# A change to a kernel

A Trainium2 kernel in raw Bass. Each change is traced through the code before it is run; then its result is given, and at the end why.

## The inputs

From the reference program:

~~~python
kernel_name = 'mk_decoder_postln_d1_seqx_r8_991e30'
~~~

The reference program's inputs, by name, type and shape:

~~~text
x: float32 [64, 128, 128]
ctx_768: float32 [64, 77, 96]
mask_BxS2_bf1: bool [64, 77]
L0_attn_W_qkv: float32 [128, 384]
L0_attn_b_qkv: float32 [384]
L0_attn_W_proj: float32 [128, 128]
L0_attn_b_proj: float32 [128]
L0_xattn_Wq: float32 [128, 128]
L0_xattn_Wk: float32 [96, 128]
L0_xattn_Wv: float32 [96, 128]
L0_xattn_Wo: float32 [128, 128]
L0_ffn_phi_w: float32 [2048, 128]
L0_ffn_phi_b: float32 [2048]
L0_ffn_expert_w: float32 [64, 128, 128]
L0_ffn_expert_b: float32 [64, 128]
~~~

## The kernel

This version passes the check below. Parts that the changes do not touch are left out, as marked.

~~~python
from contextlib import ExitStack
import numpy as np
import concourse.bass as bass
from concourse import mybir
ALU = mybir.AluOpType
ACT = mybir.ActivationFunctionType
X = mybir.AxisListType.X
F32 = mybir.dt.float32
F32R = mybir.dt.float32r
F16 = mybir.dt.float16
BF16 = mybir.dt.bfloat16
U8 = mybir.dt.uint8
B, S, D = 64, 128, 128
# ... lines 14 to 17 left out
EXPERTS, SLOTS = 64, 32
# ... lines 19 to 32 left out
def reach(eng, sem, value):
    if not isinstance(value, int) or value > 0:
        eng.wait_ge(sem, value)
class Store:
    def __init__(self, nc, ctx, stage):
        self.nc, self.ctx, self.stage = nc, ctx, stage
    def sb(self, name, shape, dt=F32):
        return self.ctx.enter_context(self.nc.sbuf_tensor(f"{self.stage}_{name}", shape, dt))
    def ps(self, name, shape, dt=F32):
        return self.ctx.enter_context(self.nc.psum_tensor(f"{self.stage}_{name}", shape, dt))
    def sem(self, name):
        return self.ctx.enter_context(self.nc.semaphore(f"{self.stage}_{name}"))
def setup(nc, io, w):
    with ExitStack() as ctx:
        st = Store(nc, ctx, "setup")
# ... lines 48 to 56 left out
        loaded, cross_loaded, rep, folded, evac = (
            st.sem(n) for n in ("loaded", "cross_loaded", "rep", "folded", "evac"))
        block = ctx.enter_context(nc.Block())
# ... lines 60 to 62 left out
        @block.sync
        def _(sync):
            for dst, src in loads:
                sync.dma_start(dst[:], src).then_inc(loaded, 16)
            sync.dma_start(w.mask[:], io["mask"]).then_inc(w.mask_loaded, 16)
        @block.scalar
        def _(act):
            for dst, src in cross_loads:
                act.dma_start(dst[:], src).then_inc(cross_loaded, 16)
            act.wait_ge(rep, 1)
            act.activation(warm[:], ones[:, 0:1], ACT.Exp)
        @block.vector
        def _(dve):
            dve.memset(ones[:], 1.0).then_inc(rep, 1)
            dve.memset(w.neg_half[:], -0.5)
            dve.memset(w.eps[:], EPS)
            dve.wait_ge(loaded, 16 * len(loads))
            dve.wait_ge(rep, 1)
            for n, c in enumerate((0, 2)):
                dve.tensor_scalar(brep[:, n, :], ones[:], bqkv[:, c:c + 1], None, ALU.mult).then_inc(rep, 1)
            dve.tensor_copy(w.ident16[:], w.ident)
            dve.tensor_scalar(w.neg_ident[:], w.ident, -1.0, None, ALU.mult)
            dve.wait_ge(cross_loaded, 16 * len(cross_loads))
            dve.tensor_scalar(w.xqs[:], w.xq[:], SCALE, None, ALU.mult)
            dve.wait_ge(folded, 1)
            dve.tensor_copy(w.m[:], pa[:, 0:128])
            dve.tensor_copy(w.w2a[:, 0:128], pa[:, 128:256])
            dve.tensor_copy(w.cvec[:], pb[:, 0:1])
# ... lines 91 to 96 stand in the diff
            pe.wait_ge(rep, 3)
            pe.matmul(pa[:, 0:128], wT[:, 0, :], wT[:, 1, :], start=True, stop=True)
            pe.matmul(pa[:, 128:256], wT[:, 2, :], wproj[:], start=True, stop=True)
            pe.matmul(pb[:, 0:1], wT[:, 1, :], bqkv[:, 0:1], start=True, stop=True)
            pe.matmul(pb[:, 1:2], wT[:, 0, :], bqkv[:, 1:2], start=True, stop=True)
            pe.matmul(pb[:, 2:3], brep[:, 0, :], bqkv[:, 1:2], start=True, stop=True)
            pe.matmul(pb[:, 128:256], brep[:, 1, :], wproj[:], start=True, stop=False)
            pe.matmul(pb[:, 128:256], ones[0:1, :], bproj[:], start=False, stop=True).then_inc(folded, 1)
def attention(nc, io, w):
    GB = 4
    GROUPS = B // GB
    x_in = io["x"].rearrange("(q b s) d -> q s b d", q=4, s=S)
    with ExitStack() as ctx:
        st = Store(nc, ctx, "attn")
# ... lines 111 to 117 left out
        mx = st.sb("mx", [128, GB])
# ... lines 119 to 125 left out
        mv = [st.sb(f"mv{i}", [128, GB, 2]) for i in range(2)]
        veps = st.sb("veps", [128, GB])
        rstd = [st.sb(f"rstd{i}", [128, GB]) for i in range(2)]
# ... lines 129 to 133 left out
        xT_loaded = [st.sem("xT_loaded0"), st.sem("xT_loaded1")]
        x_loaded = [st.sem(f"x_loaded{q}") for q in range(4)]
        (u_made, v_made, s_made, uT_ready, v_ready, rb_ready, a_ready, f_ready, p_ready, pT_made, pT_ready,
         o_made, mv_ready, rstd_ready, shift_ready, x1_ready, x1T_made, x1T_kept, low_ready, band_done, f2_done,
         mx_done, y_chain, pool_chain) = (
            st.sem(n) for n in ("u_made", "v_made", "s_made", "uT_ready", "v_ready", "rb_ready", "a_ready",
                                "f_ready", "p_ready", "pT_made", "pT_ready", "o_made", "mv_ready",
                                "rstd_ready", "shift_ready", "x1_ready", "x1T_made", "x1T_kept", "low_ready",
                                "band_done", "f2_done", "mx_done", "y_chain", "pool_chain"))
        fill_made = st.sem("fill_made")
        block = ctx.enter_context(nc.Block())
        def residual(g):
            return slice(g * 512, (g + 1) * 512)
        def groups(k, lag):
            return [k - lag] if 0 <= k - lag < GROUPS else []
        STEPS = range(GROUPS + 5)
        @block.gpsimd
        def _(pool):
# ... lines 152 to 157 stand in the diff
                    pool.tensor_tensor(band[4][:], band[1][:], band[2][:], ALU.add).then_inc(low_ready, 1)
                for g in groups(k, 3):
                    pool.wait_ge(mv_ready, g + 1)
                    pool.tensor_tensor(veps[:], mv[g % 2][:, :, 1], w.eps[:, 0:GB], ALU.add).then_inc(pool_chain, 1)
                    pool.wait_ge(pool_chain, g + 1)
                    reach(pool, x1_ready, g - 1)
                    pool.tensor_tensor(rstd[g % 2][:], veps[:], w.neg_half[:, 0:GB], ALU.pow).then_inc(rstd_ready, 1)
        @block.sync
        def _(sync):
            for g in range(GROUPS):
                reach(sync, s_made, g - 1)
                sync.dma_start(xTg[g % 2][:], io["xT"][:, residual(g)]).then_inc(xT_loaded[g % 2], 16)
                if g == 1:
                    sync.wait_ge(fill_made, 1)
                    sync.dma_start(w.fill_by_batch, w.fills[:]).then_inc(w.fill_stored, 16)
            for r in range(3):
                sync.dma_start(w.cg[r][:], io["ctxT"][:, r * 2 * JP:(r + 1) * 2 * JP]).then_inc(w.c_loaded[r], 16)
        @block.tensor
        def _(pe):
# ... lines 177 to 217 left out
        def _(act):
            for k in STEPS:
# ... lines 220 to 229 left out
                for g in groups(k, 2):
                    act.wait_ge(pT_made, g + 1)
                    reach(act, o_made, g - 1)
                    act.copy(pT[g % 2][:], psT[:]).then_inc(pT_ready, 1)
                for g in groups(k, 5):
                    act.wait_ge(x1T_made, g + 1)
                    act.copy(w.x1T[:, residual(g)], psX[:]).then_inc(x1T_kept, 1)
# ... lines 237 to 254 left out
        def _(dve):
            dve.wait_ge(w.mask_loaded, 16)
            dve.memset(w.fills[:, J:JP], -FILL)
            dve.tensor_scalar(w.fills[:, 0:J], w.mask[:], 1.0, FILL, ALU.subtract, ALU.mult).then_inc(fill_made, 1)
            for k in STEPS:
                for g in groups(k, 1):
# ... lines 261 to 265 left out
                    dve.tensor_scalar(band[2][:], av, T_01, -0.4, ALU.is_lt, ALU.mult).then_inc(band_done, 1)
                for g in groups(k, 0):
                    dve.wait_ge(v_made, g + 1)
                    reach(dve, a_ready, g)
                    dve.tensor_scalar(rb[:].rearrange("p (i b) -> p i b", i=2), V[:, :, :, 128], w.beta[:], SCALE,
                                      ALU.add, ALU.mult).then_inc(rb_ready, 1)
# ... lines 272 to 275 left out
                for g in groups(k, 3):
# ... lines 277 to 298 left out
                    ins.then_inc(mv_ready, 1)
                for g in groups(k, 1):
# ... lines 301 to 308 left out
                    dve.tensor_tensor(f2[g % 2][:], band[5][:], av, ALU.mult).then_inc(f2_done, 1)
# ... lines 310 to 312 left out
                for g in groups(k, 3):
                    dve.wait_ge(rstd_ready, g + 1)
                    reach(dve, x1_ready, g - 1)
                    dve.scalar_tensor_tensor(out=shift[g % 2][:], in0=mv[g % 2][:, :, 0], scalar=-1.0,
                                             in1=rstd[g % 2][:], op0=ALU.mult, op1=ALU.mult).then_inc(shift_ready, 1)
                for g in groups(k, 1):
                    dve.wait_ge(mx_done, g + 1)
                    dve.tensor_scalar(nb[g % 2][:], mx[:], -0.5, None, ALU.mult).then_inc(f_ready, 1)
def attend_context(nc, io, w):
# ... lines 322 to 324 left out
    with ExitStack() as ctx:
        st = Store(nc, ctx, "cross")
# ... lines 327 to 332 left out
        mx = [st.sb(f"mx{i}", [128, 128], F32R) for i in range(2)]
# ... lines 334 to 336 left out
        rs = st.sb("rs", [128, 128])
        oT = [st.sb(f"oT{i}", [128, 128]) for i in range(2)]
        y = [st.sb(f"y{i}", [128, 128]) for i in range(2)]
        stats = st.sb("stats", [128, 6])
# ... lines 341 to 347 stand in the diff
        psP = banks[0:J]
        psW = banks[:].rearrange("d i q t -> d (i q t)")
        psO = st.ps("O", [128, 2, 128])
        psM = st.ps("M", [128, 512])
        QUERY, KEY = slice(0, 256), slice(256, WIDE)
        stored = st.sem("stored")
        packed = [st.sem("packed0"), st.sem("packed1")]
        qk_made, high_ready, low_ready, kd_ready, v_made, vd_ready = (
            st.sem(n) for n in ("qk_made", "high_ready", "low_ready", "kd_ready", "v_made", "vd_ready"))
# ... lines 357 to 364 stand in the diff
        block = ctx.enter_context(nc.Block())
        PACKS = 6 * 16
        STEPS = range(-4, B + 4)
        def is_batch(n):
            return 0 <= n < B
# ... lines 370 to 375 left out
        def tokens(n):
            return slice(n * 128, n * 128 + 128)
        @block.sync
        def _(sync):
            def load_context(r):
                sync.wait_ge(v_made, r - 2)
                sync.dma_start(cg[r % 3][:], io["ctxT"][:, r * 2 * JP:(r + 1) * 2 * JP]).then_inc(c_loaded[r % 3], 16)
            sync.wait_ge(pack_set, 2)
            sync.wait_ge(w.fill_stored, 16)
            for r in range(PAIRS):
                if 3 <= r + 1 < PAIRS:
                    load_context(r + 1)
                if r == 4:
                    sync.dma_start(w.phi[:], io["phi"].rearrange("(c r) d -> r c d", r=128)).then_inc(w.phi_loaded, 16)
                    sync.dma_start(w.bias[:], io["phi_b"]).then_inc(w.phi_loaded, 16)
                sync.wait_ge(low_ready, r + 1)
                sync.dma_start(halves[r % 2].rearrange("h p c -> p h c"), qk[:].bitcast(F32))\
                    .then_inc(stored, 16)
                sync.wait_ge(stored, 16 * (r + 1))
                reach(sync, t_made, 2 * r - 2)
                own = pack[r % 2][:].bitcast(F32)
                fill = w.fill[r:r + 1].unsqueeze(1).to_broadcast([4, 4, 2 * JP])
                sync.dma_start(own[3:128:32, :, KEY], fill).then_inc(packed[r % 2], 16)
                high, low = (halves[r % 2, i].rearrange("(e q) c -> e q c", q=4) for i in range(2))
                for j, cols, src in ((0, slice(0, WIDE), high), (1, QUERY, low), (1, KEY, high), (2, QUERY, high),
                                     (2, KEY, low)):
                    sync.dma_start(own[j:128:4, :, cols], src[:, :, cols]).then_inc(packed[r % 2], 16)
        @block.tensor
        def _(pe):
            held = []
            def take_bank(reader, count):
                for sem, value in held:
                    pe.wait_ge(sem, value)
                held[:] = [(reader, count)]
            def queries_keys(r):
                take_bank(low_ready, r + 1)
                pe.wait_ge(c_loaded[r % 3], 16 * (r // 3 + 1))
                pe.matmul(psM[:, QUERY], w.xqs[:], w.x1T[:, r * 256:(r + 1) * 256], start=True, stop=True)
                pe.matmul(psM[:, KEY], w.xk[:], cg[r % 3][:], start=True, stop=True).then_inc(qk_made, 1)
            def own_values(r):
                take_bank(vd_ready, r + 1)
                for b in range(2):
                    ins = pe.matmul(psM[0:J, b * 128:(b + 1) * 128], cg[r % 3][:, b * JP:b * JP + J], w.xv[:],
                                    start=True, stop=True)
                ins.then_inc(v_made, 1)
            def turn_max(n):
                pe.wait_ge(mx_ready, 2 * n + 2)
                take_bank(mT_ready, n + 1)
                pe.matmul(psM[:, 0:128], mx[n % 2][:], w.neg_ident[:], start=True, stop=True).then_inc(m_made, 1)
            def project(n):
                pe.wait_ge(oT_ready, n + 1)
# ... lines 427 to 435 stand in the diff
                    pe.wait_ge(packed[r % 2], PACKS * (r // 2 + 1))
                pe.wait_ge(kd_ready, 2 * n + half + 1)
                reach(pe, mx_ready, 2 * n + half)
                for i in range(2):
# ... lines 440 to 443 left out
            def turned_scores(n):
                r, b = n // 2, n % 2
                reach(pe, e_ready, n)
                for q in range(4):
                    for i in range(4):
                        row = pack[r % 2][32 * i:32 * i + 32, q, :]
                        pe.matmul(psP[:, i, q, :], row[:, 256 + b * JP:256 + b * JP + J], row[:, b * 128:b * 128 + 128],
                                  start=(q == 0), stop=False, skip_group_check=True)
            def shift(n):
                pe.wait_ge(mT_ready, n + 1)
                for q in range(4):
                    for i in range(4):
                        gr = slice(32 * i, 32 * i + 32)
                        ins = pe.matmul(psP[:, i, q, :], pick[gr, q, 0:J], mT[gr, :], start=False, stop=True,
                                        skip_group_check=True)
                ins.then_inc(t_made, 1)
            def values(n, part):
                if part == 0:
                    pe.wait_ge(vd_ready, n // 2 + 1)
                    pe.wait_ge(e_ready, n + 1)
# ... lines 464 to 468 left out
            def sums(n, part):
                for i in range(2 * part, 2 * part + 2):
                    for q in range(4):
                        ins = pe.matmul(psO[32 * q:32 * q + 32, 1, :], od[:, 32 * i:32 * i + 32], pT[n % 2][:, i, q, :],
                                        start=(i == 0), stop=(i == 3), skip_group_check=True)
                if part == 1:
                    ins.then_inc(av_made, 1)
            def turn_weights(c):
                pe.wait_ge(diff_done, c + 1)
                pe.wait_ge(e_ready, B)
                for p in range(4 * c, 4 * c + 4):
                    ins = pe.transpose(psW[:, p * 128:(p + 1) * 128], w.diff[:, p, :], w.ident)
                ins.then_inc(w_made, 1)
            for n in STEPS:
# ... lines 483 to 486 left out
                if is_batch(n):
# ... lines 488 to 492 left out
                if is_batch(n - 2):
                    values(n - 2, 0)
                if is_batch(n):
                    scores(n, 1)
                if is_batch(n - 2):
                    values(n - 2, 1)
                if is_batch(n - 3):
# ... lines 500 to 510 stand in the diff
                    shift(n)
                if n == B:
                    turn_weights(0)
# ... lines 514 to 517 left out
        @block.scalar
        def _(act):
            def exponentials(n, half):
# ... lines 521 to 525 left out
                if half == 1:
                    ins.then_inc(e_ready, 1)
            def weights_high(c):
                b = slice(c * 512, (c + 1) * 512)
                act.wait_ge(w_made, c + 1)
                act.copy(w.w1h[:, b], psW[:, b]).then_inc(wh_done, 1)
            for n in STEPS:
# ... lines 533 to 540 left out
                if is_batch(n - 1):
                    exponentials(n - 1, 0)
                for r in projected(n):
                    act.wait_ge(qk_made, r + 1)
                    reach(act, stored, 16 * r)
                    act.copy(qk[:, 0, :], psM[:, 0:WIDE]).then_inc(high_ready, 1)
                for r in valued(n):
                    act.wait_ge(v_made, r + 1)
                    act.wait_ge(vd_clear, 1)
                    reach(act, av_made, 2 * r - 4)
                    act.copy(blocks(vd[r % 3][0:J]), psM[0:J, 0:256].rearrange("j (c h e) -> j c h e", c=8, h=4))\
# ... lines 552 to 571 stand in the diff
                for i in range(3):
                    ins = dve.memset(vd[i][:], 0.0)
                ins.then_inc(vd_clear, 1)
            def split_low(r):
                dve.wait_ge(high_ready, r + 1)
                dve.tensor_tensor(qk[:, 1, :], psM[:, 0:WIDE], qk[:, 0, :], ALU.subtract)\
                    .then_inc(low_ready, 1)
            def peak(n, half):
# ... lines 580 to 582 left out
                dve.tensor_reduce(mx[n % 2][:].rearrange("t (i q) -> t q i", i=4)[:, 2 * half:2 * half + 2, :],
                                  psS[:, :, 0:HW].rearrange("p q (i t) -> p q i t", i=4), X, ALU.max)\
                    .then_inc(mx_ready, 1)
            def add_residual(n):
                dve.wait_ge(pj_made, n + 1)
                reach(dve, x2_kept, n - 1)
                dve.tensor_tensor(y[n % 2][:], psM[:, 0:128], w.xres[:, tokens(n)], ALU.add).then_inc(y_done, 1)
                dve.wait_ge(y_done, n + 1)
                dve.bn_stats(stats[:], y[n % 2][:]).then_inc(st_done, 1)
            def aggregate(n):
# ... lines 593 to 610 stand in the diff
                reach(dve, pj_made, n - 1)
                dve.tensor_tensor(oT[n % 2][:], psO[:, 0, :], rs[:], ALU.mult).then_inc(oT_ready, 1)
            def differences(chunks):
                for c in chunks:
                    p = slice(4 * c, 4 * c + 4)
                    dve.tensor_tensor(w.diff[:, p, 0:127], w.phi[:, p, 0:127],
                                      w.phi[:, p, 127:128].to_broadcast([128, 4, 127]), ALU.subtract)\
                       .then_inc(diff_done, 1)
            def weights_low(c):
                b = slice(c * 512, (c + 1) * 512)
                dve.wait_ge(wh_done, c + 1)
                dve.tensor_tensor(w.w1l[:, b], psW[:, b], w.w1h[:, b], ALU.subtract)
            for n in STEPS:
# ... lines 624 to 627 left out
                if is_batch(n):
# ... lines 629 to 631 left out
                if is_batch(n):
                    peak(n, 1)
                if is_batch(n - 3):
                    add_residual(n - 3)
                    aggregate(n - 3)
                if is_batch(n - 4):
# ... lines 638 to 645 stand in the diff
                if n == B - 1:
                    dve.wait_ge(qk_made, PAIRS)
                    dve.wait_ge(w.phi_loaded, 32)
                    dve.tensor_copy(w.diff[:, :, 127], w.bias[:])
# ... lines 650 to 656 left out
        @block.gpsimd
        def _(pool):
            pool.memset(od[:], 0.0).then_inc(od_set, 1)
            pool.wait_ge(od_set, 1)
            pool.memset(blocks(od[0:J].unsqueeze(1)), 1.0).then_inc(od_set, 1)
            for i in range(2):
                pool.wait_ge(od_set, i + 2)
                pool.memset(pT[i][64:128], 0.0).then_inc(od_set, 1)
            pool.wait_ge(od_set, 4)
            def own_keys(n):
                r, b = n // 2, n % 2
                pool.wait_ge(packed[r % 2], PACKS * (r // 2 + 1))
                reach(pool, s_made, 2 * n - 2)
                keys = pack[r % 2][:, :, 256 + b * JP:256 + (b + 1) * JP].unsqueeze(2)
                for q in (slice(0, 2), slice(2, 4)):
                    pool.tensor_tensor(kd[n % 2][:, q], keys[:, q].to_broadcast([128, 2, 4, JP]),
                                       w.own.unsqueeze(1).unsqueeze(3).to_broadcast([128, 2, 4, JP]), ALU.mult)\
                        .then_inc(kd_ready, 1)
            def normalise(n):
                pool.wait_ge(mv_ready, n + 1)
                pool.tensor_tensor(veps[:], mv[n % 2][:, 1:2], w.eps[:, 0:1], ALU.add).then_inc(ve_done, 1)
                pool.wait_ge(ve_done, n + 1)
                reach(pool, x2_kept, n - 1)
                pool.tensor_tensor(rstd[n % 2][:], veps[:], w.neg_half[:, 0:1], ALU.pow).then_inc(rstd_ready, 1)
                pool.wait_ge(rstd_ready, n + 1)
                pool.tensor_scalar(w.xres[:, tokens(n)], y[n % 2][:], mv[n % 2][:, 0:1], rstd[n % 2][:],
                                   ALU.subtract, ALU.mult).then_inc(x2_kept, 1)
            for n in STEPS:
                if is_batch(n + 1):
                    own_keys(n + 1)
                if is_batch(n - 3):
                    normalise(n - 3)
def gather_slots(nc, io, w, psX):
# ... lines 690 to 692 left out
    with ExitStack() as ctx:
        st = Store(nc, ctx, "gather")
        mx = [st.sb(f"mx{i}", [128, 2, 16], F32R) for i in range(2)]
# ... lines 696 to 704 left out
        psL = [st.ps(f"L{i}", [128, 2, 512]) for i in range(2)]
        x2h_ready, x2l_ready = st.sem("x2h_ready"), st.sem("x2l_ready")
        (l_made, low_max, mx_ready, kept, shifted, e_ready, sum_done, rinv_ready, d_ready, d_read, dh_ready, dl_ready,
         x_made) = (
            st.sem(n) for n in ("l_made", "low_max", "mx_ready", "kept", "shifted", "e_ready", "sum_done", "rinv_ready",
                                "d_ready", "d_read", "dh_ready", "dl_ready", "x_made"))
        stored = [st.sem(f"stored{i}") for i in range(KEEPS)]
        block = ctx.enter_context(nc.Block())
# ... lines 713 to 718 left out
        def _(sync):
            sync.dma_start(w.we[:], io["expert_w"].rearrange("n d h -> d n h")).then_inc(w.we_loaded, 16)
            sync.dma_start(w.beT[:], io["expert_bT"]).then_inc(w.be_loaded, 16)
            for u in range(UNITS):
                sync.wait_ge(kept, 2 * u + 2)
                sync.dma_start(w.kept[rows(u), u % 2], keep[u % KEEPS][:]).then_inc(stored[u % KEEPS], 16)
            for i in range(KEEPS):
                sync.wait_ge(stored[i], 16 * len(range(i, UNITS, KEEPS)))
        @block.tensor
        def _(pe):
            for k in ORDER:
                for u in units(k, 0):
# ... lines 731 to 736 left out
                    ins.then_inc(l_made, 1)
                for u in units(k, 1):
                    pe.wait_ge(mx_ready, u + 1)
# ... lines 740 to 744 left out
                    ins.then_inc(shifted, 1)
# ... lines 746 to 757 left out
        def _(act):
            def keep_bank(u, i):
                act.copy(keep[u % KEEPS][:, :, 16 * i:16 * i + 16],
                         psL[u % 2][:, i, :].rearrange("t (n p) -> t p n", n=16)[:, MADE:SLOTS, :]).then_inc(kept, 1)
            for k in ORDER:
                for u in units(k, 0):
                    act.wait_ge(l_made, u + 1)
                    reach(act, stored[u % KEEPS], 16 * (u // KEEPS))
                    keep_bank(u, 1)
                for u in units(k, 1):
                    act.wait_ge(shifted, u + 1)
                    reach(act, d_ready, u - 1)
                    act.activation(e[u % 2][:], psL[u % 2][:].rearrange("p i (n s) -> p i n s", n=16), ACT.Exp)\
                        .then_inc(e_ready, 1)
# ... lines 772 to 774 left out
                for u in units(k, 2):
                    t, j = u // 2, u % 2
                    if j == 0:
                        reach(act, x_made, u - 2)
                        act.copy(x2h[t % 2][:], w.xres[:, rows(u)]).then_inc(x2h_ready, 1)
                    act.wait_ge(d_ready, u + 1)
                    reach(act, x_made, u - 1)
                    act.copy(dh[j][:], dd[u % 4][:, 0, :]).then_inc(dh_ready, 1)
        @block.vector
        def _(dve):
            for k in ORDER:
                for u in units(k, 0):
                    by_expert = psL[u % 2][:].rearrange("p i (n s) -> p i n s", n=16)
                    dve.wait_ge(l_made, u + 1)
                    reach(dve, shifted, u - 1)
                    dve.tensor_reduce(mx[u % 2][:, 0, :], by_expert[:, 0], X, ALU.max).then_inc(low_max, 1)
                    dve.wait_ge(kept, 2 * u + 1)
                    dve.tensor_reduce(mx[u % 2][:, 1, :], by_expert[:, 1], X, ALU.max).then_inc(mx_ready, 1)
                for u in units(k, 1):
                    dve.wait_ge(e_ready, u + 1)
                    reach(dve, rinv_ready, u - 1)
                    dve.tensor_reduce(rsum[u % 2][:].rearrange("p (i n) -> p i n", i=2), e[u % 2][:], X, ALU.add)\
                        .then_inc(sum_done, 1)
                    dve.wait_ge(sum_done, u + 1)
                    reach(dve, d_ready, u - 1)
                    dve.reciprocal(rinv[u % 2][:], rsum[u % 2][:]).then_inc(rinv_ready, 1)
# ... lines 801 to 808 left out
        def _(pool):
            for k in ORDER:
                for u in units(k, 3):
                    pool.wait_ge(dh_ready, u + 1)
                    reach(pool, x_made, u - 1)
                    pool.tensor_tensor(dl[u % 2][:], dd[u % 4][:, 0, :], dh[u % 2][:], ALU.subtract).then_inc(dl_ready, 1)
                for u in units(k, 1):
                    pool.wait_ge(rinv_ready, u + 1)
                    reach(pool, d_read, u - 3)
                    reach(pool, dl_ready, u - 3)
                    pool.tensor_tensor(
                        dd[u % 4][:].rearrange("p i (n s) -> p i n s", n=16), e[u % 2][:],
                        rinv[u % 2][:].rearrange("p (i n) -> p i n", i=2).unsqueeze(3).to_broadcast([128, 2, 16, 32]),
                        ALU.mult).then_inc(d_ready, 1)
def run_experts(nc, w, psX):
    with ExitStack() as ctx:
        st = Store(nc, ctx, "expert")
        xt = st.sb("xt", [128, 4, 512])
        stats = st.sb("stats", [128, 16, 6])
        mv = st.sb("mv", [128, 16, 2])
        veps = st.sb("veps", [128, 16])
        rstd = st.sb("rstd", [128, 16])
# ... lines 831 to 837 left out
        (xt_ready, t_made, st_done, mv_ready, ve_done, rstd_ready, n_ready, z_ready, zT_made, zT_ready, y_made,
         y_ready, yT_made, yT_ready, yk_made) = (
            st.sem(n) for n in ("xt_ready", "t_made", "st_done", "mv_ready", "ve_done", "rstd_ready", "n_ready",
                                "z_ready", "zT_made", "zT_ready", "y_made", "y_ready", "yT_made", "yT_ready", "yk_made"))
        block = ctx.enter_context(nc.Block())
        PARTS = [range(4 * c, 4 * c + 4) for c in range(4)]
        @block.vector
        def _(dve):
            for c in range(4):
                dve.tensor_scalar(xt[:, c, :], psX[:, c, :], 65000.0, -33000.0, ALU.min, ALU.max).then_inc(xt_ready, 1)
            def statistics(c):
# ... lines 849 to 851 left out
                ins.then_inc(st_done, 1)
                dve.wait_ge(st_done, c + 1)
# ... lines 854 to 856 left out
                ins.then_inc(mv_ready, 1)
            def normalise(c):
                dve.wait_ge(rstd_ready, c + 1)
                for k in PARTS[c]:
                    ins = dve.tensor_scalar(n[:, k, :], psT[:, k, :], mv[:, k, 0:1], rstd[:, k:k + 1],
                                            ALU.subtract, ALU.mult)
                ins.then_inc(n_ready, 1)
# ... lines 864 to 876 left out
        def _(pool):
            for low, high in ((w.w1h, w.w2h), (w.w1l, w.w2l)):
                pool.tensor_copy(high[:].rearrange("d (p n) -> d n p", n=EXPERTS),
                                 low[:].rearrange("d (n p) -> d n p", n=EXPERTS)[:, :, 0:MADE])
            for c in range(4):
                p = slice(4 * c, 4 * c + 4)
                pool.wait_ge(mv_ready, c + 1)
                pool.tensor_tensor(veps[:, p], mv[:, p, 1], w.eps[:, p], ALU.add).then_inc(ve_done, 1)
                pool.wait_ge(ve_done, c + 1)
                pool.tensor_tensor(rstd[:, p], veps[:, p], w.neg_half[:, p], ALU.pow).then_inc(rstd_ready, 1)
        @block.tensor
        def _(pe):
# ... lines 889 to 925 left out
        def _(act):
            def keep_products(c):
                act.wait_ge(y_made, c + 1)
                act.copy(y[:, 4 * c:4 * c + 4, :], psY[:, c, :].rearrange("s (k h) -> s k h", k=4)).then_inc(y_ready, 1)
            for c in range(4):
                p = slice(4 * c, 4 * c + 4)
                act.wait_ge(n_ready, c + 1)
                act.activation(z[:, p, :], n[:, p, :], ACT.Tanh).then_inc(z_ready, 1)
                act.wait_ge(zT_made, c + 1)
                act.copy(zT[:, c, :], psT[:, p, :].rearrange("d k s -> d (k s)")).then_inc(zT_ready, 1)
                if c > 1:
                    keep_products(c - 2)
            keep_products(2)
            keep_products(3)
            for c in range(4):
                act.wait_ge(yk_made, c + 1)
                act.copy(w.yk[:, 4 * c:4 * c + 4, :], psT[:, 4 * c:4 * c + 4, :])
def mix_slots(nc, w, out):
# ... lines 944 to 946 left out
    with ExitStack() as ctx:
        st = Store(nc, ctx, "mix")
# ... lines 949 to 951 left out
        mx = [st.sb(f"mx{i}", [128, 16], F32R) for i in range(2)]
        e = [st.sb(f"e{i}", [128, 16, EXPERTS]) for i in range(2)]
        sums = [st.sb(f"sums{i}", [128, 16]) for i in range(2)]
        rinv = [st.sb(f"rinv{i}", [128, 16]) for i in range(2)]
        cc = [st.sb(f"c{i}", [128, 16, EXPERTS]) for i in range(2)]
# ... lines 957 to 959 left out
        mv = [st.sb(f"mv{i}", [128, 2]) for i in range(2)]
        veps = st.sb("veps", [128, 1])
        rstd = [st.sb(f"rstd{i}", [128, 1]) for i in range(2)]
        shift = [st.sb(f"shift{i}", [128, 1]) for i in range(2)]
        res = [st.sb(f"res{i}", [128, 2, 128]) for i in range(2)]
# ... lines 965 to 973 stand in the diff
        loaded = [st.sem(f"loaded{i}") for i in range(READS)]
        stored = [st.sem("stored0"), st.sem("stored1")]
        block = ctx.enter_context(nc.Block())
        def units(k, lag):
# ... lines 978 to 981 left out
        @block.sync
        def _(sync):
            def load(t):
                reach(sync, less_ready, t - READS + 1)
                sync.dma_start(read[t % READS][:], w.kept[t * 128:(t + 1) * 128]).then_inc(loaded[t % READS], 16)
            for t in range(READS - 1):
                load(t)
            for t in range(TILES + 4):
                if t + READS - 1 < TILES:
                    load(t + READS - 1)
                if t >= 4 and t % 2 == 0:
                    p = (t - 4) // 2
                    sync.wait_ge(res_ready, 2 * p + 2)
                    sync.dma_start(out[p * 256:(p + 1) * 256, :].rearrange("(b s) d -> s b d", b=2), res[p % 2][:])\
                        .then_inc(stored[p % 2], 16)
            for i in range(2):
                sync.wait_ge(stored[i], 16 * (TILES // 4))
        @block.tensor
        def _(pe):
            for k in ORDER:
                for t in tiles(k, 0):
                    at = slice(t * 128, t * 128 + 128)
                    reach(pe, e_ready, 2 * t - 3)
                    for n, (xs, ws) in enumerate(((w.xh, w.w2h), (w.xl, w.w2h), (w.xh, w.w2l))):
                        for i in range(2):
                            ins = pe.matmul(psL[t % 2][:, i, :], xs[:, at], ws[:, 512 * i:512 * i + 512],
                                            start=n == 0, stop=n == 2)
# ... lines 1009 to 1019 stand in the diff
                    if u % 2 == 0:
                        reach(pe, y_done, t - 1)
                    for c in range(8):
                        ins = pe.matmul(psY[t % 2][:, 0:128], cT[u % 2][:, c, :], w.yk[:, 8 * (u % 2) + c, :],
                                        start=(u % 2 == 0 and c == 0), stop=(u % 2 == 1 and c == 7))
                    ins.then_inc(cT_read, 1)
                for u in units(k, 2):
                    pe.wait_ge(c_ready, u + 1)
                    reach(pe, cT_ready, u)
                    for c in range(8):
                        ins = pe.transpose(psT[:, c, :], cc[u % 2][:, 2 * c:2 * c + 2, :], w.ident)
                    ins.then_inc(cT_made, 1)
        @block.scalar
        def _(act):
            for k in ORDER:
                for u in units(k, 3):
                    act.wait_ge(cT_made, u + 1)
                    reach(act, cT_read, u - 1)
                    act.copy(cT[u % 2][:], psT[:]).then_inc(cT_ready, 1)
# ... lines 1039 to 1044 stand in the diff
                    act.wait_ge(less_ready, t + 1)
                    act.activation(e[1][:].rearrange("t p (i n) -> t i p n", i=2), less[t % 2][:], ACT.Exp)\
                        .then_inc(e_ready, 1)
                for t in tiles(k, 8):
                    act.wait_ge(shift_ready, t + 1)
                    if t >= 4:
                        act.wait_ge(stored[t // 2 % 2], 16 * (t // 4))
                    act.activation(res[t // 2 % 2][:, t % 2, :], y[t % 2][:], ACT.Identity, bias=shift[t % 2][:],
                                   scale=rstd[t % 2][:]).then_inc(res_ready, 1)
        @block.vector
        def _(dve):
            def invert_sums(u):
                dve.wait_ge(e_ready, u + 1)
                dve.tensor_reduce(sums[u % 2][:], e[u % 2][:], X, ALU.add).then_inc(sum_done, 1)
                dve.wait_ge(sum_done, u + 1)
                reach(dve, c_ready, u - 1)
                dve.reciprocal(rinv[u % 2][:], sums[u % 2][:]).then_inc(rinv_ready, 1)
            for k in ORDER:
                for t in tiles(k, 2):
                    invert_sums(2 * t + 1)
# ... lines 1065 to 1070 stand in the diff
                    dve.wait_ge(loaded[t % READS], 16 * (t // READS + 1))
# ... lines 1072 to 1077 stand in the diff
                    dve.tensor_tensor(y[t % 2][:], psY[t % 2][:, 0:128], w.xres[:, t * 128:(t + 1) * 128], ALU.add)\
                        .then_inc(y_done, 1)
                    dve.wait_ge(y_done, t + 1)
                    dve.bn_stats(stats[:], y[t % 2][:]).then_inc(st_done, 1)
                    dve.wait_ge(st_done, t + 1)
                    dve.memset(w.scratch[:], 0.0)
                    dve.bn_aggr(mv[t % 2][:], stats[:]).then_inc(mv_ready, 1)
                for t in tiles(k, 1):
                    invert_sums(2 * t)
        @block.gpsimd
        def _(pool):
            def divide(u):
                pool.wait_ge(rinv_ready, u + 1)
                reach(pool, cT_made, u - 1)
                pool.tensor_tensor(cc[u % 2][:], e[u % 2][:],
                                   rinv[u % 2][:].unsqueeze(2).to_broadcast([128, 16, EXPERTS]), ALU.mult)\
                    .then_inc(c_ready, 1)
            for k in ORDER:
# ... lines 1096 to 1098 left out
                for t in tiles(k, 1):
                    pool.wait_ge(high_ready, t + 1)
                    reach(pool, e_ready, 2 * t - 2)
                    pool.tensor_tensor(less[t % 2][:], read[t % READS][:],
                                       high[t % 2][:].unsqueeze(1).unsqueeze(3).to_broadcast([128, 2, 16, 32]),
                                       ALU.subtract).then_inc(less_ready, 1)
                for t in tiles(k, 7):
                    pool.wait_ge(mv_ready, t + 1)
                    pool.tensor_tensor(veps[:], mv[t % 2][:, 1:2], w.eps[:, 0:1], ALU.add).then_inc(ve_done, 1)
                    pool.wait_ge(ve_done, t + 1)
                    reach(pool, res_ready, t - 1)
                    pool.tensor_tensor(rstd[t % 2][:], veps[:], w.neg_half[:, 0:1], ALU.pow).then_inc(rstd_ready, 1)
                    pool.wait_ge(rstd_ready, t + 1)
# ... lines 1112 to 1115 left out
def decoder_block(nc, io, out):
    with ExitStack() as ctx:
        st = Store(nc, ctx, "kept")
        w = Weights()
        x1T_space = ExitStack()
        w.xres = st.sb("xres", [128, TOKENS])
        w.xh = st.sb("xh", [128, TOKENS], F32R)
        w.xl = st.sb("xl", [128, TOKENS], F32R)
        w.consts = st.sb("consts", [128, C_END])
        w.ident = w.consts[:, C_IDENT:C_ROW]
# ... lines 1126 to 1129 left out
        w.neg_ident = st.sb("neg_ident", [128, 128], F32R)
# ... lines 1131 to 1133 left out
        w.c_loaded = [st.sem(f"c_loaded{i}") for i in range(3)]
        w.mask_loaded, w.fill_stored = st.sem("mask_loaded"), st.sem("fill_stored")
        w.phi_loaded, w.we_loaded, w.be_loaded = (st.sem(n) for n in ("phi_loaded", "we_loaded", "be_loaded"))
# ... lines 1137 to 1194 left out
~~~

## The check

Each version is built for the chip and then run in the instruction-level simulator with its race detector on. The run must end, and the outputs must be finite and agree with the reference within bounds. A version can fail by a data race, a semaphore race, a deadlock, NaN or inf, wrong values, a read of memory that it has not written, or a refusal by the build. The simulator fills memory that was never written with NaN and refuses most reads of bytes that still belong to an earlier tile.

## Change 1, to the kernel above

~~~diff
--- before.py
+++ after.py
@@ -91,6 +91,9 @@
             dve.tensor_copy(w.w2a[:, 128:129], pb[:, 1:2])
             dve.tensor_copy(w.beta[:], pb[:, 2:3])
             dve.tensor_copy(w.b2[:], pb[:, 128:256]).then_inc(evac, 1)
+        @block.gpsimd
+        def _(pool):
+            pool.memset(w.xh[96:128].bitcast(F32), 1.0)
         @block.tensor
         def _(pe):
             pe.wait_ge(loaded, 16 * len(loads))
@@ -152,6 +155,7 @@
             for q in range(4):
                 pool.dma_start(w.xres[:, q * 2048:(q + 1) * 2048].rearrange("s (b d) -> s b d", d=D), x_in[q])\
                     .then_inc(x_loaded[q], 16)
+            pool.memset(w.xl[96:128].bitcast(F32), 0.0)
             for k in STEPS:
                 for g in groups(k, 1):
                     pool.wait_ge(band_done, 3 * g + 1)
@@ -341,7 +345,6 @@
         mv = [st.sb(f"mv{i}", [128, 2]) for i in range(2)]
         veps = st.sb("veps", [128, 1])
         rstd = [st.sb(f"rstd{i}", [128, 1]) for i in range(2)]
-        xp = [st.sb(f"xp{i}", [128, 128]) for i in range(2)]
         halves = nc.dram_tensor("cross_halves", (2, 2, 128, WIDE), F32, kind="Internal").ap()
         psS = st.ps("S", [128, 2, 512])
         banks = st.ps("P", [128, 4, 4, 128])
@@ -357,8 +360,8 @@
         s_made, mx_ready, m_made, mT_ready, t_made, e_ready, av_made, rs_ready, oT_ready = (
             st.sem(n) for n in ("s_made", "mx_ready", "m_made", "mT_ready", "t_made", "e_ready", "av_made", "rs_ready",
                                 "oT_ready"))
-        pj_made, y_done, st_done, mv_ready, ve_done, rstd_ready, x2_ready, x2_kept, xT_made, xh_ready, xl_ready = (
-            st.sem(n) for n in ("pj_made", "y_done", "st_done", "mv_ready", "ve_done", "rstd_ready", "x2_ready",
+        pj_made, y_done, st_done, mv_ready, ve_done, rstd_ready, x2_kept, xT_made, xh_ready, xl_ready = (
+            st.sem(n) for n in ("pj_made", "y_done", "st_done", "mv_ready", "ve_done", "rstd_ready",
                                 "x2_kept", "xT_made", "xh_ready", "xl_ready"))
         diff_done, w_made, wh_done = (st.sem(n) for n in ("diff_done", "w_made", "wh_done"))
         pack_set, consts_set, vd_clear, od_set = (st.sem(n) for n in ("pack_set", "consts_set", "vd_clear", "od_set"))
@@ -427,9 +430,9 @@
                 take_bank(y_done, n + 1)
                 pe.matmul(psM[:, 0:128], oT[n % 2][:], w.xo[:], start=True, stop=True).then_inc(pj_made, 1)
             def turn_x2(n):
-                pe.wait_ge(x2_ready, n + 1)
+                pe.wait_ge(x2_kept, n + 1)
                 take_bank(xl_ready, n + 1)
-                pe.transpose(psM[:, 0:128], xp[n % 2][:], w.ident).then_inc(xT_made, 1)
+                pe.transpose(psM[:, 0:128], w.xres[:, tokens(n)], w.ident).then_inc(xT_made, 1)
             def scores(n, half):
                 r, b = n // 2, n % 2
                 if half == 0:
@@ -500,11 +503,11 @@
                     project(n - 3)
                 if is_batch(n - 2):
                     sums(n - 2, 0)
+                if is_batch(n):
+                    turn_max(n)
+                    turned_scores(n)
                 if is_batch(n - 4):
                     turn_x2(n - 4)
-                if is_batch(n):
-                    turned_scores(n)
-                    turn_max(n)
                 if is_batch(n - 2):
                     sums(n - 2, 1)
                 if is_batch(n):
@@ -552,20 +555,19 @@
                         .then_inc(vd_ready, 1)
                 if is_batch(n - 1):
                     exponentials(n - 1, 1)
-                if is_batch(n - 4):
-                    act.wait_ge(xT_made, n - 3)
-                    act.copy(w.xh[:, tokens(n - 4)], psM[:, 0:128]).then_inc(xh_ready, 1)
                 if is_batch(n):
                     act.wait_ge(m_made, n + 1)
                     reach(act, t_made, n)
                     act.copy(mT[:], psM[:, 0:128]).then_inc(mT_ready, 1)
+                if is_batch(n - 4):
+                    act.wait_ge(xT_made, n - 3)
+                    act.copy(w.xh[0:127, tokens(n - 4)], psM[0:127, 0:128]).then_inc(xh_ready, 1)
         @block.vector
         def _(dve):
             for i in range(2):
                 dve.tensor_copy(pack[i][:, :, QUERY], w.fill_row.unsqueeze(2).to_broadcast([128, 4, 256]))
                 dve.memset(pack[i][:, :, KEY].bitcast(F32), 0.0).then_inc(pack_set, 1)
             for i in range(2):
-                dve.memset(xp[i][:, 127:128], 1.0)
                 dve.memset(mx[i][:].bitcast(F32), 0.0)
             dve.tensor_copy(pick[:], w.sel.unsqueeze(2).to_broadcast([128, 4, JP])).then_inc(consts_set, 1)
             def clear_values():
@@ -593,18 +595,13 @@
                 dve.wait_ge(st_done, n + 1)
                 dve.memset(w.scratch[:], 0.0)
                 dve.bn_aggr(mv[n % 2][:], stats[:]).then_inc(mv_ready, 1)
-            def normalise(n):
-                dve.wait_ge(rstd_ready, n + 1)
-                reach(dve, xT_made, n - 1)
-                dve.tensor_scalar(xp[n % 2][:, 0:127], y[n % 2][:, 0:127], mv[n % 2][:, 0:1], rstd[n % 2][:],
-                                  ALU.subtract, ALU.mult).then_inc(x2_ready, 1)
             def invert_sums(n):
                 dve.wait_ge(av_made, n + 1)
                 reach(dve, oT_ready, n)
                 dve.reciprocal(rs[:], psO[:, 1, :]).then_inc(rs_ready, 1)
             def low_part(n):
                 dve.wait_ge(xh_ready, n + 1)
-                dve.tensor_tensor(w.xl[:, tokens(n)], psM[:, 0:128], w.xh[:, tokens(n)], ALU.subtract)\
+                dve.tensor_tensor(w.xl[0:127, tokens(n)], psM[0:127, 0:128], w.xh[0:127, tokens(n)], ALU.subtract)\
                     .then_inc(xl_ready, 1)
             def divide(n):
                 dve.wait_ge(rs_ready, n + 1)
@@ -638,8 +635,6 @@
                     low_part(n - 4)
                 if n == B + 2:
                     weights_low(1)
-                if is_batch(n - 3):
-                    normalise(n - 3)
                 if is_batch(n - 2):
                     invert_sums(n - 2)
                     divide(n - 2)
@@ -965,9 +960,9 @@
         psL = [st.ps(f"L{i}", [128, 2, 512]) for i in range(2)]
         psT = st.ps("T", [128, 8, 128])
         psY = [st.ps(f"Y{i}", [128, 512]) for i in range(2)]
-        (l_made, mx_ready, shifted, high_ready, less_ready, e_ready, sum_done, rinv_ready, c_ready, cT_made, cT_ready,
+        (l_made, mx_ready, shifted, lowered, high_ready, less_ready, e_ready, sum_done, rinv_ready, c_ready, cT_made, cT_ready,
          cT_read) = (
-            st.sem(n) for n in ("l_made", "mx_ready", "shifted", "high_ready", "less_ready", "e_ready", "sum_done",
+            st.sem(n) for n in ("l_made", "mx_ready", "shifted", "lowered", "high_ready", "less_ready", "e_ready", "sum_done",
                                 "rinv_ready", "c_ready", "cT_made", "cT_ready", "cT_read"))
         y_done, st_done, mv_ready, ve_done, rstd_ready, shift_ready, res_ready = (
             st.sem(n) for n in ("y_done", "st_done", "mv_ready", "ve_done", "rstd_ready", "shift_ready", "res_ready"))
@@ -1009,11 +1004,9 @@
                     ins.then_inc(l_made, 1)
                 for t in tiles(k, 1):
                     pe.wait_ge(mx_ready, t + 1)
-                    for i in range(2):
-                        ins = pe.matmul(psL[t % 2][:, i, :], w.neg_ident[:],
-                                        mx[t % 2][:, 8 * i:8 * i + 8].unsqueeze(2).to_broadcast([128, 8, EXPERTS]),
-                                        start=False, stop=True, skip_group_check=True)
-                    ins.then_inc(shifted, 1)
+                    pe.matmul(psL[t % 2][:, 0, :], w.neg_ident[:],
+                              mx[t % 2][:, 0:8].unsqueeze(2).to_broadcast([128, 8, EXPERTS]),
+                              start=False, stop=True, skip_group_check=True).then_inc(shifted, 1)
                 for u in units(k, 4):
                     t = u // 2
                     pe.wait_ge(cT_ready, u + 1)
@@ -1039,6 +1032,7 @@
                 for t in tiles(k, 1):
                     reach(act, c_ready, 2 * t - 1)
                     act.wait_ge(shifted, t + 1)
+                    act.wait_ge(lowered, t + 1)
                     act.activation(e[0][:].rearrange("t p n -> t (p n)"),
                                    psL[t % 2][:].rearrange("t i x -> t (i x)"), ACT.Exp).then_inc(e_ready, 1)
                     reach(act, c_ready, 2 * t)
@@ -1065,6 +1059,7 @@
                 for t in tiles(k, 0):
                     dve.wait_ge(l_made, t + 1)
                     reach(dve, shifted, t - 1)
+                    reach(dve, lowered, t - 1)
                     dve.tensor_reduce(mx[t % 2][:].rearrange("t (i p) -> t i p", i=2),
                                       psL[t % 2][:].rearrange("t i (p n) -> t i p n", p=8), X, ALU.max)\
                         .then_inc(mx_ready, 1)
@@ -1072,6 +1067,11 @@
                     reach(dve, less_ready, t - 1)
                     dve.tensor_reduce(high[t % 2][:], read[t % READS][:].rearrange("t i p n -> t p i n"),
                                       mybir.AxisListType.XY, ALU.max).then_inc(high_ready, 1)
+                    dve.wait_ge(mx_ready, t + 1)
+                    second = psL[t % 2][:, 1, :].rearrange("t (p n) -> t p n", p=8)
+                    dve.tensor_tensor(second, second,
+                                      mx[t % 2][:, 8:16].bitcast(F32).unsqueeze(2).to_broadcast([128, 8, EXPERTS]),
+                                      ALU.subtract).then_inc(lowered, 1)
                 for t in tiles(k, 7):
                     dve.wait_ge(cT_read, 2 * t + 2)
                     reach(dve, res_ready, t - 1)
~~~

### Trace

1. The hunks, in order.
- H1 (setup): a new Pool block sets `w.xh[96:128]` to 1.0 through an F32 view.
- H2 (attention, Pool): sets `w.xl[96:128]` to 0.0.
- H3, H4: `xp` and `x2_ready` go.
- H5: `turn_x2` waits on `x2_kept` and transposes `w.xres[:, tokens(n)]` into `psM`.
- H6: PE order becomes `turn_max(n)`, `turned_scores(n)`, `turn_x2(n-4)`.
- H7: ACT copies `mT` before `xh`; the `xh` copy covers partitions 0:127.
- H8, H9, H10: the `xp` memset and DVE `normalise` go; `low_part` covers 0:127.
- H11 (mix): new semaphore `lowered`.
- H12: PE shifts only `psL[t % 2][:, 0, :]`.
- H13: ACT waits on `lowered`.
- H14: DVE `reach(dve, lowered, t - 1)`.
- H15: DVE subtracts `mx[:, 8:16]` in place on `psL[t % 2][:, 1, :]`.

2. Values of `xh` and `xl`. The old `xp` held normalised columns 0:127 and 1.0 in column 127, so after the transpose partition 127 of `xh` was 1.0 and of `xl` was 1.0 − 1.0 = 0. Pool's `normalise` writes `w.xres[:, tokens(n)]` from the same `y`, `mv`, `rstd` with the same subtract and mult. Partitions 0:127 therefore get the same numbers. Is partition 127 written before its first read? The memsets write partitions 96 to 127 over all tokens in earlier blocks; the copies rewrite 0 to 126 and leave 127 at 1.0 and 0.0. The passing code hands `w.beta` from setup to attention with no semaphore, which shows that the block boundary orders writes. Whether `w.xh` or `w.xl` has another use in lines 1137 to 1194 is left out. The memsets are Pool on SBUF, starting at partition 96, and their Pool neighbours touch `w.xres` and `band`, different bytes.

3. The read of `w.xres` by `turn_x2(n)`. `pe.wait_ge(x2_kept, n + 1)` is met by the increment on Pool's own write of batch n: value 1 for n = 0, 64 for n = 63. Nothing printed in this block rewrites those tokens afterwards. The operand is F32 in SBUF with `w.ident`, as `xp` was. Can the wait cycle? Pool's `normalise(n-4)` runs in step n−1 and needs `mv_ready`, from DVE step n−1, which needs `pj_made` from PE step n−1, all ahead of PE step n.

4. `psM` hand-over. `take_bank` records the last reader at trace time, so the chain follows the new order: `project(n-3)` holds `y_done`, `turn_max(n)` waits `y_done >= n-2` and holds `mT_ready`, `turn_x2(n-4)` waits `mT_ready >= n+1` and holds `xl_ready`. ACT now copies `mT` first, matching PE. For n = 10: `turn_max` needs `mx_ready >= 22` (DVE `peak(10, 1)`) and `y_done >= 8` (`add_residual(7)`, next on DVE). ACT copies `mT`, `mT_ready` = 11; PE transposes batch 6, `xT_made` = 7; ACT gives `xh_ready` = 7; DVE `low_part(6)` gives `xl_ready` = 7. DVE's later `invert_sums(8)` needs `av_made >= 9` from `sums(8, 1)`, which follows `turn_x2(6)` and needs nothing later from DVE. `turned_scores(10)` needs `e_ready >= 10`, from `exponentials(9, 1)`, ahead of the `mT` copy on ACT. At n = 0 there is no `turn_x2`; at n = 64 to 67 no `turn_max`, and `turn_x2(60)` waits on `y_done >= 62` from `add_residual(61)`, ahead of `low_part(60)`. The chain has no cycle.

5. Waits removed with DVE `normalise`: `rstd_ready` and `xT_made`. The second guarded `xp`, now gone. DVE rewrites `y[n % 2]` behind `reach(dve, x2_kept, n - 1)`, and Pool is now the only later reader, so that line covers `y` and `mv`. Pool rewrites `rstd` behind `reach(pool, x2_kept, n - 1)`.

6. Mix, banks and values. `psL[i]` is [128, 2, 512] F32, 2 KiB per half, so half 0 and half 1 are separate banks. The old matmul added −mx per slot; H15 subtracts `mx[:, 8:16]` from half 1 viewed as [128, 8, 64], and 8 × 64 = 512 matches `EXPERTS`. One PSUM tensor input, a 4-byte write, both legal by the Trainium skill's "PSUM — Partial Sum Buffer". The next logits for that bank start with `start=n == 0`, so the DVE write does not disturb accumulation.

7. Ordering of H15 on `psL[t % 2][:, 1, :]`. Before it: PE's logits and DVE's max reduce, both behind `dve.wait_ge(mx_ready, t + 1)`. PE's shift at the same time writes half 0, another bank. After it: ACT's Exp waits `lowered >= t + 1`. PE rewrites the bank for tile t+2 behind `reach(pe, e_ready, 2 * t - 3)`, with t+2 in place of t: `e_ready >= 2t + 1`, the Exp of tile t. For tile 0: PE tile 2 waits `e_ready >= 1`, which follows `lowered >= 1`. `lowered` has one incrementer, in order, 1 per tile.

8. `mx[t % 2]` reuse. The reduce of tile t overwrites what tile t−2 used. `reach(dve, shifted, t - 1)` covers PE's read, and `reach(dve, lowered, t - 1)` covers the new DVE read: t = 2 waits 1, from tile 0's subtract. The F32 view reads bytes the reduce of the same tile wrote under the name `mx`.

9. Does `lowered` close a cycle? The subtract of tile t sits behind `loaded[t % READS]` and `reach(dve, less_ready, t - 1)` on DVE. ACT's Exp of tile t now depends on both. `less_ready >= t-1` is Pool's tile t−2, needing `high_ready >= t-1` and `e_ready >= 2t-6`, both older tiles. Pool's earlier `divide` calls need `rinv_ready` from DVE. `invert_sums(2 * t)` for lag 1 is last in step k = 2t+1 and waits for `e_ready >= 2t + 1`; the subtract of tile t was issued in step k = 2t, earlier on DVE when `ORDER` ascends. `load(t)` needs `less_ready >= t - READS + 1`, but sync issues it after waiting `res_ready` for pair p = (t' − 4)//2 at loop index t' = t − READS; that already gated `high(t)` in the passing code, and the subtract stands directly behind `high(t)`. DVE's stalls are thus unchanged apart from its own `mx_ready` and `lowered`, so only ACT waits longer, for an instruction that needs nothing from ACT's tile t. `ORDER`, `tiles` and `READS` are defined in lines left out.

10. Remaining neighbours. The DVE instruction after the subtract is the `y` add on `psY`, a different tensor. `low_part` reads `xh[0:127]` behind `xh_ready`, all operands starting at partition 0. Space falls by two `xp` tiles; one semaphore goes and one comes, in different blocks.

11. Weighing. No step found an unordered access, a cycle, an unwritten read or a changed value. The riskiest new access is the in-place DVE write on `psL[t % 2][:, 1, :]`, closed by `dve.wait_ge(mx_ready, t + 1)` before it, `act.wait_ge(lowered, t + 1)` after it and `reach(pe, e_ready, 2 * t - 3)` for reuse. The residual risk lies in the memsets of `w.xh` and `w.xl`, whose F32 views and possible other uses the printed lines do not settle. The version is expected to pass.

Verdict before the run: it passes the check (chance of passing: 72 in 100).

### Result

The version failed with a data race.

~~~text
RaceCondition: Serialization hazard (Pool instruction with Q7 core 0 writing SBUF partitions 96-111 then Pool instruction with Q7 core 6 writing SBUF partitions 96-111): the earlier instruction is Pool instruction #10 and engine Pool is only synchronized with Pool instructions through #5 when the current instruction issues; two Q7 cores both reading, or both writing, the same 16 SBUF partitions at the same time can corrupt data and hang the Pool engine (seen on trn2 hardware). Make the Pool engine wait for the earlier instruction's completion before it issues the current one.
Earlier instruction:
I-123 :  PL Memset out=[dt.float32@kept_xl_set+786432:[[8192, 32], [1, 8192]]] mode=Const constant=0 
Current instruction:
I-125 :  PL TensorTensor wait:S[attn_band_done]>=1 out=[dt.float32@attn_band4_set:[[512, 128], [1, 512]]] in=[dt.float32@attn_band1_set:[[512, 128], [1, 512]], dt.float32@attn_band2_set:[[512, 128], [1, 512]]] op=AluOpType.add  update:S[attn_low_ready]++1
~~~

## Why change 1 failed

Another version passed the same check. Against the failing version:

~~~diff
--- before.py
+++ after.py
@@ -143,7 +143,7 @@
                                 "f_ready", "p_ready", "pT_made", "pT_ready", "o_made", "mv_ready",
                                 "rstd_ready", "shift_ready", "x1_ready", "x1T_made", "x1T_kept", "low_ready",
                                 "band_done", "f2_done", "mx_done", "y_chain", "pool_chain"))
-        fill_made = st.sem("fill_made")
+        fill_made, row_set = st.sem("fill_made"), st.sem("row_set")
         block = ctx.enter_context(nc.Block())
         def residual(g):
             return slice(g * 512, (g + 1) * 512)
@@ -155,7 +155,8 @@
             for q in range(4):
                 pool.dma_start(w.xres[:, q * 2048:(q + 1) * 2048].rearrange("s (b d) -> s b d", d=D), x_in[q])\
                     .then_inc(x_loaded[q], 16)
-            pool.memset(w.xl[96:128].bitcast(F32), 0.0)
+            pool.memset(w.xl[96:128].bitcast(F32), 0.0).then_inc(row_set, 1)
+            pool.wait_ge(row_set, 1)
             for k in STEPS:
                 for g in groups(k, 1):
                     pool.wait_ge(band_done, 3 * g + 1)
~~~

The added line `pool.memset(w.xl[96:128].bitcast(F32), 0.0)` carries no increment and no wait on its completion follows it. The message names it as I-123, a write to 32 partitions from 96. The later Pool write I-125, `pool.tensor_tensor(band[4][:], band[1][:], band[2][:], ALU.add)`, waits only on `band_done >= 1`, a DVE count that says nothing of the memset. It covers 128 partitions.

The deciding rule comes from the message: two Q7 cores must not both write the same 16 partitions at once, whatever the bytes. The message puts core 0 on partitions 96 to 111 for the memset and core 6 there for the add (6 × 16 = 96). The Trainium skill's "GPSIMD Engine Reference" states that consecutive Pool instructions are no barrier between cores.

In the passing kernel the add has the same wait, but the printed Pool lines before it were DMAs only. The repair, `.then_inc(row_set, 1)` with `pool.wait_ge(row_set, 1)`, holds Pool until the memset completes, a real cure. The message reports corruption and hangs on trn2; a chip was not run.

The trace in hindsight. Step 2 went wrong: "their Pool neighbours touch `w.xres` and `band`, different bytes." It assumed that disjoint bytes make two Pool instructions safe without a wait, and closed on that alone. The printed code showed a memset starting at partition 96 with no `then_inc`, followed by a Pool write to all of `band[4]` gated only by `band_done`. It also showed the guarded form in `attend_context`: `pool.memset(pT[i][64:128], 0.0).then_inc(od_set, 1)`, with `od_set` waits before and after, although `od` and `pT` are different tensors. That pattern, with the skill's warning on consecutive Pool instructions, pointed at the gap.

Step 11 blamed residual risk on "F32 views and possible other uses", which the passing version keeps unchanged, and ranked the `psL` write riskiest. Step 2 also misdescribed the setup memset of `w.xh`: it is alone in its Pool block and has no such neighbour. No second fault was named.

To carry over. When a change adds a GpSimd instruction on a partition range that does not start at 0, check that the next Pool instruction in the same block that starts at another partition and also writes (or also reads) those partitions waits for its completion or follows an explicit drain, even where the two tensors differ.
